# A change to a kernel

A Trainium2 kernel in Tile for eight cores. Each change is traced through the code before it is run; then its result is given, and at the end why.

## The inputs

From the reference program:

~~~python
kernel_name = 'mk_flamingo_gated_d1_seqx_r8_c419df'
~~~

The reference program's inputs, by name, type and shape, before any split over the cores:

~~~text
x: bfloat16 [8, 256, 128]
ctx_1024: bfloat16 [8, 512, 128]
g_xattn: bfloat16 [1]
g_ffn: bfloat16 [1]
L0_xattn_ln_gamma: bfloat16 [128]
L0_xattn_ln_beta: bfloat16 [128]
L0_xattn_w_q: bfloat16 [128, 1024]
L0_xattn_w_kv: bfloat16 [128, 2048]
L0_xattn_w_out: bfloat16 [1024, 128]
L0_xattn_b_out: bfloat16 [128]
L0_xattn_gate: bfloat16 [1]
L0_ffn_gate_w: bfloat16 [128, 8]
L0_ffn_w1: bfloat16 [8, 128, 512]
L0_ffn_w2: bfloat16 [8, 512, 128]
~~~

## The kernel

This version passes the check below.

~~~python
import math
from concourse import bass, mybir
from concourse.libnrt import PhysicalAddress, get_dma_mask_from_physical, logical_to_physical_core_id
_AX = ("core_a", "core_b", "hbm")
F32 = mybir.dt.float32
BF = mybir.dt.bfloat16
I32 = mybir.dt.int32
ACT = mybir.ActivationFunctionType
ALU = mybir.AluOpType
ENG = mybir.EngineType
X = mybir.AxisListType.X
def input_shard_spec():
    return {"x": (_AX, None, None), "ctx_1024": (_AX, None, None)}
def kernel(tc, ins, outs):
    nc = tc.nc
    out = outs[0]
    V, S, G, T = nc.vector, nc.scalar, nc.gpsimd, nc.tensor
    NP = 8
    CAP = 160.0
    EPS = 1e-5
    with (
        tc.manual_schedule(engines={ENG.PE, ENG.Activation, ENG.DVE}),
        tc.sbuf_pool(name="const", bufs=1) as cp,
        tc.sbuf_pool(name="work", bufs=3) as wp,
        tc.psum_pool(name="ps_j", bufs=4) as psj,
    ):
        S.preload_act_table_set("natural_log_exp_and_others")
        x_sb = cp.tile([128, 2, 128], BF, name="x_sb")
        ctx_sb = cp.tile([128, 4, 128], BF, name="ctx_sb")
        wqa = cp.tile([128, 256], BF, name="wqa")
        wqb = cp.tile([128, 768], BF, name="wqb")
        wka = cp.tile([128, 256], BF, name="wka")
        wkb = cp.tile([128, 768], BF, name="wkb")
        wv = cp.tile([128, 1024], BF, name="wv")
        wo = cp.tile([128, 8, 128], BF, name="wo")
        w1 = cp.tile([128, 8, 512], BF, name="w1")
        w2 = cp.tile([128, 8, 4, 128], BF, name="w2")
        gw = cp.tile([128, 8], BF, name="gw")
        gb = cp.tile([128, 2], BF, name="gb")
        bcol = cp.tile([128, 1], BF, name="bcol")
        gta = cp.tile([128, 2], BF, name="gta")
        gtf = cp.tile([128, 1], BF, name="gtf")
        nc.sync.dma_start(out=x_sb[:], in_=ins["x"][0].rearrange("(p q) d -> p q d", q=2))
        nc.scalar.dma_start(out=ctx_sb[:], in_=ins["ctx_1024"][0].rearrange("(p k) d -> p k d", k=4))
        nc.sync.dma_start(out=wka[:], in_=ins["L0_xattn_w_kv"][:, 0:256])
        nc.scalar.dma_start(out=gb[:, 0:1], in_=ins["L0_xattn_ln_gamma"][:].unsqueeze(1))
        nc.sync.dma_start(out=gb[:, 1:2], in_=ins["L0_xattn_ln_beta"][:].unsqueeze(1))
        nc.sync.dma_start(out=wqa[:], in_=ins["L0_xattn_w_q"][:, 0:256])
        nc.sync.dma_start(out=wv[:], in_=ins["L0_xattn_w_kv"][:, 1024:2048])
        nc.sync.dma_start(out=wkb[:], in_=ins["L0_xattn_w_kv"][:, 256:1024])
        nc.sync.dma_start(out=wqb[:], in_=ins["L0_xattn_w_q"][:, 256:1024])
        nc.sync.dma_start(out=wo[:], in_=ins["L0_xattn_w_out"].rearrange("(c p) d -> p c d", p=128))
        nc.sync.dma_start(out=w1[:], in_=ins["L0_ffn_w1"].rearrange("e d f -> d e f"))
        nc.sync.dma_start(out=w2[:], in_=ins["L0_ffn_w2"].rearrange("e (p c) d -> p e c d", c=4))
        ident = cp.tile([128, 128], BF, name="ident")
        tri = cp.tile([128, 128], BF, name="tri")
        ones = cp.tile([128, 256], BF, name="ones")
        onef = cp.tile([128, 1], F32, name="onef")
        gg = cp.tile([128, 18], BF, name="gg")
        gxg = cp.tile([128, 18], BF, name="gxg")
        gf = cp.tile([128, 9], F32, name="gf")
        gfx = cp.tile([128, 9], F32, name="gfx")
        bcc = cp.tile([128, 1], F32, name="bcc")
        bcb = cp.tile([128, 128], BF, name="bcb")
        warm = cp.tile([128, 512], BF, name="warm")
        wgt = cp.tile([128, 2, 8], F32, name="wgt")
        eps1 = cp.tile([128, 1], F32, name="eps1")
        eps2 = cp.tile([128, 1], F32, name="eps2")
        every = cp.tile([128, 8, 256], BF, name="every")
        allc = cp.tile([128, 8, 8], BF, name="allc")
        rmask = cp.tile([128, 8, 8], BF, name="rmask")
        vaug = cp.tile([128, 4, 16, 66], BF, name="vaug")
        V.memset(ones[:], 1.0)
        V.memset(warm[:], 0.0)
        V.memset(eps1[:], EPS)
        V.memset(eps2[:], EPS * EPS)
        V.memset(onef[:], 1.0)
        V.memset(vaug[:, :, :, 64:65], 1.0)
        V.memset(gf[:, 8:9], 1.0 / 128)
        G.dma_start(out=gta[:, 0:1], in_=ins["g_xattn"][:].partition_broadcast(128))
        G.dma_start(out=gta[:, 1:2], in_=ins["L0_xattn_gate"][:].partition_broadcast(128))
        G.affine_select(out=ident[:], in_=ones[:, 0:128], compare_op=ALU.is_equal, fill=0.0, base=0, pattern=[[-1, 128]], channel_multiplier=1)
        G.dma_start(out=bcol[:], in_=ins["L0_xattn_b_out"][:].unsqueeze(1))
        G.dma_start(out=gw[:], in_=ins["L0_ffn_gate_w"][:, :])
        G.dma_start(out=gtf[:], in_=ins["g_ffn"][:].partition_broadcast(128))
        pid = nc.partition_id()
        tabd = nc.inline_tensor(_rank_table(), name="rank_table")
        G.dma_start(out=rmask[:].rearrange("p r e -> p (r e)"), in_=tabd[bass.ds(pid, 1), :].rearrange("a b -> (a b)").partition_broadcast(128))
        def warmup(n, cols=512):
            d = psj.tile([128, 512], F32, name="wu", tag="pj")
            for i in range(n):
                T.matmul(d[:, 0:cols], ones[:, 0:128], warm[:, 0:cols], start=True, stop=True)
        warmup(5)
        ctxT = cp.tile([128, 512], BF, name="ctxT")
        tp = psj.tile([128, 4, 128], BF, name="tp", tag="pj")
        for k in range(4):
            T.transpose(tp[:, k, :], ctx_sb[:, k, :], ident[:])
        st = cp.tile([128, 2, 6], F32, name="st")
        mv = cp.tile([128, 2, 2], F32, name="mv")
        r1 = cp.tile([128, 2], F32, name="r1")
        xh = cp.tile([128, 2, 128], BF, name="xh")
        xc = cp.tile([128, 2, 128], BF, name="xc")
        for q in range(2):
            V.bn_stats(st[:, q, :], x_sb[:, q, :])
        for q in range(2):
            V.bn_aggr(mv[:, q, :], st[:, q, :])
        S.activation(r1[:], mv[:, :, 1], ACT.Ln, bias=eps2[:], scale=1.0 + EPS)
        S.activation(r1[:], r1[:], ACT.Exp, scale=-0.5)
        S.copy(ctxT[:], tp[:].rearrange("p a b -> p (a b)"))
        gbf = cp.tile([128, 2], F32, name="gbf")
        for q in range(2):
            V.tensor_scalar(xh[:, q, :], x_sb[:, q, :], mv[:, q, 0:1], r1[:, q:q + 1], op0=ALU.subtract, op1=ALU.mult)
        V.tensor_copy(gbf[:], gb[:])
        for q in range(2):
            G.tensor_scalar(xc[:, q, :], x_sb[:, q, :], mv[:, q, 0:1], None, op0=ALU.subtract)
        tga = cp.tile([128, 2], F32, name="tga")
        tgf = cp.tile([128, 1], F32, name="tgf")
        gx = cp.tile([128, 1], F32, name="gx")
        def tanh(dst, src):
            S.activation(dst[:], src[:], ACT.Exp, scale=2.0)
            S.activation(dst[:], dst[:], ACT.Ln, bias=onef[:])
            S.activation(dst[:], dst[:], ACT.Exp, scale=-1.0)
            G.tensor_scalar(dst[:], dst[:], -2.0, 1.0, op0=ALU.mult, op1=ALU.add)
        tanh(tga, gta)
        G.tensor_tensor(gx[:], tga[:, 0:1], tga[:, 1:2], op=ALU.mult)
        for q in range(2):
            ks = slice(q * 64, q * 64 + 64)
            G.affine_select(out=tri[ks].rearrange("p (a b) -> p a b", a=2), in_=ones[ks, 0:128].rearrange("p (a b) -> p a b", a=2), compare_op=ALU.is_ge, fill=0.0, base=-q, pattern=[[1, 2], [2, 64]], channel_multiplier=-2)
        G.iota(wgt[:], pattern=[[0, 2], [-1, 8]], base=8, channel_multiplier=0, allow_small_or_imprecise_dtypes=True)
        G.memset(allc[:], 0.0)
        wsa = cp.tile([128, 8, 64], F32, name="wsa")
        wsb = cp.tile([128, 8, 32], F32, name="wsb")
        woc = cp.tile([128, 8, 128], BF, name="woc")
        G.tensor_tensor(wsa[:], wo[:, :, 0:64], wo[:, :, 64:128], op=ALU.add)
        a, b, n = wsa, wsb, 32
        while n >= 1:
            G.tensor_tensor(b[:, :, 0:n], a[:, :, 0:n], a[:, :, n:2 * n], op=ALU.add)
            a, b, n = b, a, n // 2
        G.tensor_scalar(a[:, :, 0:1], a[:, :, 0:1], 1.0 / 128, None, op0=ALU.mult)
        wof = cp.tile([128, 8, 128], F32, name="wof")
        G.tensor_tensor(wof[:], wo[:], a[:, :, 0:1].to_broadcast([128, 8, 128]), op=ALU.subtract)
        G.tensor_scalar(woc[:], wof[:], gx[:], None, op0=ALU.mult)
        G.memset(every[:], 0.0)
        xT = cp.tile([128, 256], BF, name="xT")
        qT = cp.tile([128, NP, 256], BF, name="qT")
        kT = cp.tile([128, NP, 512], BF, name="kT")
        recall = cp.tile([128, NP, 2, 2, 1], F32, name="recall")
        aTall = cp.tile([128, NP, 2, 128], BF, name="aTall")
        x2 = cp.tile([128, 2, 128], F32, name="x2")
        xcT = cp.tile([128, 256], BF, name="xcT")
        xr = cp.tile([128, 256], BF, name="xr")
        woT = cp.tile([128, 8, 128], BF, name="woT")
        wgg = cp.tile([128, 8, 18], BF, name="wgg")
        pts, pvs, ats = {}, {}, {}
        def proj_k(p, ev=None):
            a = psj.tile([128, 512], F32, name="kq", tag="pj")
            w = wka[:, p * 128:(p + 1) * 128] if p < 2 else wkb[:, (p - 2) * 128:(p - 1) * 128]
            T.matmul(a[:], w, ctxT[:], start=True, stop=True)
            (ev or V.tensor_copy)(kT[:, p, :], a[:])
        def proj_q(p, n=2, ev=None):
            b = psj.tile([128, n, 256], F32, name="qq", tag="pj")
            for i in range(n):
                r = p + i
                w = wqa[:, r * 128:(r + 1) * 128] if r < 2 else wqb[:, (r - 2) * 128:(r - 1) * 128]
                T.matmul(b[:, i], w, xT[:], start=True, stop=True)
            (ev or V.tensor_copy)(qT[:, p:p + n, :], b[:])
        def proj_v(j, kk):
            a = psj.tile([128, 2, 4, 64], F32, name="vv", tag="pj")
            for i in range(2):
                k = kk * 2 + i
                T.matmul(a[:, i], ctxT[:, k * 128:(k + 1) * 128], wv[:, j * 256:j * 256 + 256], start=True, stop=True)
            V.tensor_copy(vaug[:, kk * 2:kk * 2 + 2, j * 4:j * 4 + 4, 0:64], a[:])
        with (
            tc.psum_pool(name="ps_s", bufs=2) as pss,
        ):
            def smm(p, kh):
                sc = pss.tile([128, 2, 2, 256], F32, name="sc", tag="sc")
                for i in range(2):
                    kc = kh * 2 + i
                    for h in range(2):
                        T.matmul(sc[:, h, i, :], kT[h * 64:h * 64 + 64, p, kc * 128:(kc + 1) * 128], qT[h * 64:h * 64 + 64, p, :], start=True, stop=True)
                pts[p, kh] = sc
            def sexp(p, kh):
                pt = wp.tile([128, 2, 2, 256], BF, name="pt", tag="pt", bufs=5)
                S.activation(pt[:], pts[p, kh][:], ACT.Exp, scale=0.125)
                pts[p, kh] = pt
            def pvmm(p, kh):
                if kh == 0:
                    pvs[p] = psj.tile([128, 2, 2, 65], F32, name="pv", tag="pj")
                pv, pt = pvs[p], pts[p, kh]
                for i in range(2):
                    kc = kh * 2 + i
                    for h in range(2):
                        for q in range(2):
                            first = kh == 0 and i == 0 and h == 0 and q == 0
                            T.matmul(pv[:, q, h, :], pt[:, h, i, q * 128:(q + 1) * 128], vaug[:, kc, 2 * p + h, 0:65], start=first, stop=(kc == 3), skip_group_check=True)
            def norm(p):
                pv = pvs[p]
                V.reciprocal(recall[:, p], pv[:, :, :, 64:65])
                at = wp.tile([128, 2, 2, 64], BF, name="at", tag="at")
                V.tensor_tensor(at[:], pv[:, :, :, 0:64], recall[:, p].to_broadcast([128, 2, 2, 64]), op=ALU.mult)
                ats[p] = at
            def outp(p, copy=True):
                at = ats[p]
                ta = psj.tile([128, 2, 128], BF, name="ta", tag="pj")
                for q in range(2):
                    T.transpose(ta[:, q, :], at[:, q, :, :].rearrange("p h d -> p (h d)"), ident[:])
                if copy:
                    V.tensor_copy(aTall[:, p], ta[:])
                ats[p] = ta
            def outT(opT, p):
                if p < 0:
                    for q in range(2):
                        T.matmul(opT[:].rearrange("p (h q j) -> p q h j", h=2, q=2)[:, q], xc[:, q, :], ident[:].rearrange("p (h j) -> p h j", h=2), start=(q == 0), stop=False, skip_group_check=True)
                else:
                    T.matmul(opT[:], woc[:, p, :], aTall[:, p].rearrange("p a b -> p (a b)"), start=False, stop=(p == NP - 1), skip_group_check=True)
            def evx(opT, q):
                S.activation(xcT[:, q * 128:(q + 1) * 128], opT[:, q * 128:(q + 1) * 128], ACT.Identity, bias=bcc[:])
            def logits(lg, p):
                for q in range(2):
                    if p < 0:
                        T.matmul(lg[:, q, :], bcb[:], gxg[:], start=(q == 0), stop=False, skip_group_check=True)
                        T.matmul(lg[:, q, :], xr[:, q * 128:(q + 1) * 128], gg[:], start=False, stop=False, skip_group_check=True)
                    else:
                        T.matmul(lg[:, q, :], aTall[:, p, q, :], wgg[:, p, :], start=False, stop=(p == NP - 1), skip_group_check=True)
            def small():
                gm = psj.tile([128, 9], F32, name="gm", tag="pj")
                T.matmul(gm[:, 0:8], ones[:, 0:128], gw[:], start=True, stop=True)
                T.matmul(gm[:, 8:9], ones[:, 0:128], bcol[:], start=True, stop=True)
                V.scalar_tensor_tensor(gf[:, 0:8], gm[:, 0:8], -1.0 / 128, gw[:], op0=ALU.mult, op1=ALU.add)
                V.scalar_tensor_tensor(bcc[:], gm[:, 8:9], -1.0 / 128, bcol[:], op0=ALU.mult, op1=ALU.add)
                G.tensor_copy(gg[:, 0:9], gf[:])
                G.tensor_tensor(gg[:, 9:18], gf[:], gg[:, 0:9], op=ALU.subtract)
                G.tensor_scalar(gfx[:], gf[:], gx[:], None, op0=ALU.mult)
                G.tensor_copy(gxg[:, 0:9], gfx[:])
                G.tensor_tensor(gxg[:, 9:18], gfx[:], gxg[:, 0:9], op=ALU.subtract)
                G.tensor_scalar(bcc[:], bcc[:], gx[:], None, op0=ALU.mult)
                G.tensor_copy(bcb[:], bcol[:].to_broadcast([128, 128]))
            warmup(1)
            tx = psj.tile([128, 2, 128], BF, name="tx", tag="pj")
            for q in range(2):
                T.transpose(tx[:, q, :], xh[:, q, :], ident[:])
            V.tensor_scalar(xT[:].rearrange("p (h q j) -> p q h j", h=2, q=2), tx[:].rearrange("p q (h j) -> p q h j", h=2), gbf[:, 0:1], gbf[:, 1:2], op0=ALU.mult, op1=ALU.add)
            proj_k(0, S.copy)
            txr = pss.tile([128, 2, 128], BF, name="txr", tag="sc")
            for q in range(2):
                T.transpose(txr[:, q, :], x_sb[:, q, :], ident[:])
            S.copy(xr[:].rearrange("p (h q j) -> p q h j", h=2, q=2), txr[:].rearrange("p q (h j) -> p q h j", h=2))
            proj_q(0, 1)
            proj_k(1, None)
            smm(0, 0)
            sexp(0, 0)
            proj_q(1, 1)
            proj_v(0, 0)
            smm(0, 1)
            sexp(0, 1)
            proj_v(0, 1)
            proj_k(2)
            small()
            def wot(i):
                tw = psj.tile([128, 4, 128], BF, name="tw", tag="pj")
                for c in range(4):
                    T.transpose(tw[:, c, :], wo[:, i * 4 + c, :], ident[:])
                V.tensor_copy(woT[:, i * 4:i * 4 + 4, :], tw[:])
            def wog():
                wp_ = psj.tile([128, 8, 18], F32, name="wp_", tag="pj")
                for c in range(8):
                    T.matmul(wp_[:, c, :], woT[:, c, :], gxg[:], start=(c == 0), stop=True, skip_group_check=True)
                wf = cp.tile([128, 8, 9], F32, name="wf")
                V.tensor_reduce(wf[:], wp_[:].rearrange("p c (h e) -> p c e h", h=2), axis=X, op=ALU.add)
                G.tensor_copy(wgg[:, :, 0:9], wf[:])
                G.tensor_tensor(wgg[:, :, 9:18], wf[:], wgg[:, :, 0:9], op=ALU.subtract)
            before = {1: [lambda: proj_k(4)], 2: [lambda: proj_k(5)], 3: [lambda: proj_k(6)], 4: [lambda: proj_k(7)], 5: [lambda: wot(0)], 6: [lambda: wot(1)]}
            after = {
                0: [lambda: proj_v(1, 0), lambda: proj_k(3), lambda: proj_q(3, 1, S.copy)],
                1: [lambda: proj_v(1, 1), lambda: proj_q(4, 1, S.copy)],
                2: [lambda: proj_v(2, 0), lambda: proj_q(5, 1, S.copy)],
                3: [lambda: proj_v(2, 1), lambda: proj_q(6, 1, S.copy)],
                4: [lambda: proj_v(3, 0), lambda: proj_q(7, 1)],
                5: [lambda: proj_v(3, 1)],
                6: [wog, lambda: tanh(tgf, gtf)],
            }
            for p in range(NP - 1):
                smm(p + 1, 0)
                sexp(p + 1, 0)
                smm(p + 1, 1)
                if p == 0:
                    proj_q(2, 1)
                sexp(p + 1, 1)
                if p > 0:
                    outp(p - 1)
                for f in before.get(p, []):
                    f()
                pvmm(p, 0)
                pvmm(p, 1)
                norm(p)
                for f in after.get(p, []):
                    f()
            p = NP - 1
            pvmm(p, 0)
            pvmm(p, 1)
            outp(p - 1, False)
            lg = psj.tile([128, 2, 18], F32, name="lg", tag="pj")
            g1 = cp.tile([128, NP * 4], F32, name="g1")
            g2 = cp.tile([128, NP * 4], F32, name="g2")
            good = cp.tile([128, 1], F32, name="good")
            ngood = cp.tile([1, 1], I32, name="ngood")
            rcf = recall[:].rearrange("p a b c d -> p (a b c d)")
            pv = pvs[p]
            V.reciprocal(recall[:, p], pv[:, :, :, 64:65])
            tas, tz = [], []
            for q in range(2):
                at = wp.tile([128, 2, 64], BF, name="at", tag="at")
                V.tensor_tensor(at[:], pv[:, q, :, 0:64], recall[:, p, q].to_broadcast([128, 2, 64]), op=ALU.mult)
                tas.append(at)
                if q == 0:
                    V.tensor_scalar(g1[:], rcf, 1e-30, None, op0=ALU.is_ge)
            S.copy(aTall[:, p - 1], ats[p - 1][:])
            opT = psj.tile([128, 256], F32, name="opT", tag="pj")
            for i in range(-1, 4):
                outT(opT, i)
            for q in range(2):
                ta = pss.tile([128, 128], BF, name="ta", tag="sc")
                T.transpose(ta[:], tas[q][:].rearrange("p h d -> p (h d)"), ident[:])
                tz.append(ta)
                outT(opT, 4 + q)
            V.scalar_tensor_tensor(g2[:], rcf, 1e30, g1[:], op0=ALU.is_le, op1=ALU.mult, accum_out=good[:])
            for q in range(2):
                V.tensor_copy(aTall[:, p, q], tz[q][:])
            gp = psj.tile([1, 1], F32, name="gp", tag="pj")
            T.matmul(gp[:], good[:], onef[:], start=True, stop=True)
            S.copy(ngood[:], gp[:])
            outT(opT, 6)
            outT(opT, p)
            evx(opT, 0)
            for i in range(-1, 3):
                logits(lg, i)
            flag = nc.values_load(ngood[:], min_val=0, max_val=128 * NP * 4, skip_runtime_bounds_check_because="the value is only compared, never used as an address")
            with tc.If(flag < 128 * NP * 4):
                _exact_attention(tc, nc, cp, pss, NP, qT, kT, vaug, ident, aTall)
                for i in range(-1, NP):
                    outT(opT, i)
                    if i < 3:
                        logits(lg, i)
                evx(opT, 0)
            evx(opT, 1)
        with (
            tc.psum_pool(name="ps_h", bufs=3) as psh,
            tc.psum_pool(name="ps_y", bufs=1) as psy,
        ):
            st2 = cp.tile([128, 2, 6], F32, name="st2")
            mv2 = cp.tile([128, 2, 2], F32, name="mv2")
            r2 = cp.tile([128, 2], F32, name="r2")
            lv = cp.tile([128, 2], F32, name="lv")
            lgs = cp.tile([128, 2, 9], F32, name="lgs")
            mx = cp.tile([128, 2, 1], F32, name="mx")
            ls = cp.tile([128, 2, 8], F32, name="ls")
            eq = cp.tile([128, 2, 8], F32, name="eq")
            m2 = cp.tile([128, 2, 1], F32, name="m2")
            oh = cp.tile([128, 2, 8], BF, name="oh")
            ohf = cp.tile([128, 2, 8], F32, name="ohf")
            xm = cp.tile([128, 8, 128], BF, name="xm")
            cnt = cp.tile([128, 8], BF, name="cnt")
            om = cp.tile([128, 8, 8], F32, name="om")
            off = cp.tile([128, 1, 8], F32, name="off")
            pe = cp.tile([128, 2, 8], F32, name="pe")
            pr = cp.tile([128, 2], F32, name="pr")
            rt = cp.tile([128, 2], F32, name="rt")
            rs = cp.tile([128, 2], F32, name="rs")
            lw = cp.tile([128, 2], F32, name="lw")
            ps_ = cp.tile([128, 2, 8], F32, name="ps_")
            pos = cp.tile([128, 2, 1], F32, name="pos")
            wt = cp.tile([128, 2], F32, name="wt")
            yacc = cp.tile([128, 1, 128], F32, name="yacc")
            y = cp.tile([128, 2, 128], BF, name="y")
            NS = 16
            DVE_RELU = (5, 7, 11)
            hbs, yps, yts = {}, {}, {}
            def mm1(h, s):
                q, e = divmod(s, 8)
                for c in range(4):
                    T.matmul(h[:, c, :], w1[:, e, c::4], xm[:, e, :] if q else xcT[:, 0:128], start=True, stop=True)
            def ffn1(s):
                h = psh.tile([128, 4, 128], F32, name="h", tag="h")
                mm1(h, s)
                hb = wp.tile([128, 4, 128], BF, name="hb", tag="hb", bufs=6)
                if s in DVE_RELU:
                    V.tensor_scalar_max(hb[:], h[:], 0.0)
                else:
                    S.activation(hb[:], h[:], ACT.Relu)
                hbs[s] = hb
            def ffn2(s):
                e = s % 8
                if s == 0:
                    yts[0] = psy.tile([128, 4, 128], F32, name="yp", tag="yp")
                elif s == 8:
                    yts[2] = psj.tile([128, 128], F32, name="yj", tag="pj")
                elif s == 4:
                    yts[1] = psj.tile([128, 4, 128], F32, name="yj", tag="pj")
                dst = yts[s // 4][:, s % 4, :] if s < 8 else yts[2][:]
                for c in range(4):
                    T.matmul(dst, hbs[s][:, c, :], w2[:, e, c, :], start=(c == 0 and s in (0, 4, 8)), stop=(c == 3), skip_group_check=True)
            def comb4(t, eng):
                z = wp.tile([128, 4, 128], BF, name="z", tag="z", bufs=3)
                q, b = divmod(t, 2)
                V.tensor_tensor(z[:], yts[t][:], ohf[:, q, b * 4:b * 4 + 4].unsqueeze(2).to_broadcast([128, 4, 128]), op=ALU.mult)
                eng.tensor_tensor(z[:, 0:2], z[:, 0:2], z[:, 2:4], op=ALU.add)
                eng.tensor_tensor(z[:, 0], z[:, 0], z[:, 1], op=ALU.add)
                return z
            tx2 = psj.tile([128, 2, 128], BF, name="tx2", tag="pj")
            ffn1(0)
            ffn1(1)
            for i in range(3, NP):
                logits(lg, i)
            for q in range(2):
                T.transpose(tx2[:, q, :], xcT[:, q * 128:(q + 1) * 128], ident[:])
            V.tensor_reduce(lgs[:], lg[:].rearrange("p q (h e) -> p q e h", h=2), axis=X, op=ALU.add)
            V.reduce_max(mx[:], lgs[:, :, 0:8], axis=X)
            V.tensor_tensor(ls[:], lgs[:, :, 0:8], mx[:].to_broadcast([128, 2, 8]), op=ALU.subtract)
            V.scalar_tensor_tensor(eq[:], ls[:], 0.0, wgt[:], op0=ALU.is_ge, op1=ALU.mult)
            V.reduce_max(m2[:], eq[:], axis=X)
            V.tensor_tensor(oh[:], wgt[:], m2[:].to_broadcast([128, 2, 8]), op=ALU.is_equal)
            V.bn_stats(st2[:, 0, :], tx2[:, 0, :])
            V.tensor_tensor(ohf[:], wgt[:], m2[:].to_broadcast([128, 2, 8]), op=ALU.is_equal)
            V.bn_stats(st2[:, 1, :], tx2[:, 1, :])
            V.bn_aggr(mv2[:, 0, :], st2[:, 0, :])
            V.bn_aggr(mv2[:, 1, :], st2[:, 1, :])
            ffn1(2)
            ffn2(0)
            ffn1(3)
            ffn2(1)
            ffn1(4)
            cn = psj.tile([128, 8], F32, name="cn", tag="pj")
            for q in range(2):
                T.matmul(cn[:], ones[:, 0:128], oh[:, q, :], start=(q == 0), stop=(q == 1))
            V.tensor_copy(cnt[:], cn[:])
            V.tensor_scalar(x2[:, 0, :], tx2[:, 0, :], lgs[:, 0, 8:9], None, op0=ALU.add)
            with tc.collective(replica_groups=[list(range(8))], shared_outs=[allc[:]], sems=1) as cc:
                inc = cc.remote_dma_broadcast_einops(allc[:], cnt[:], remote_sem=cc.sems[0], repeat="R p c -> S p R c")
                cc.wait_inc(cc.sems[0], inc, acquire=[allc[:]])
            ffn2(2)
            S.activation(lv[:], mv2[:, :, 1], ACT.Ln, bias=eps1[:])
            S.activation(r2[:], lv[:], ACT.Exp, scale=-0.5)
            G.tensor_scalar(rt[:], r2[:], tgf[:], None, op0=ALU.mult)
            ffn1(5)
            mks = []
            def masks(b):
                mk = psj.tile([128, 4, 128], F32, name="mk", tag="pj")
                for e in range(4):
                    T.matmul(mk[:, e, :], oh[:, 1, b * 4 + e:b * 4 + e + 1].to_broadcast([128, 128]), ident[:], start=(e == 0), stop=(e == 3), skip_group_check=True)
                mks.append(mk)
            def masked(b):
                V.tensor_tensor(xm[:, b * 4:b * 4 + 4, :], mks[b][:], xcT[:, 128:256].unsqueeze(1).to_broadcast([128, 4, 128]), op=ALU.mult)
            masks(0)
            ffn2(3)
            cu = psj.tile([128, 2, 8], F32, name="cu", tag="pj")
            for q in range(2):
                T.matmul(cu[:, q, :], tri[:], oh[:, q, :], start=(q == 0), stop=False, skip_group_check=True)
            T.matmul(cu[:, 1, :], ones[:, 0:128], oh[:, 0, :], start=False, stop=True, skip_group_check=True)
            ffn1(6)
            V.tensor_scalar(x2[:, 1, :], tx2[:, 1, :], lgs[:, 1, 8:9], None, op0=ALU.add)
            masked(0)
            for s in range(7, NS):
                ffn1(s)
                if s == 7:
                    masks(1)
                ffn2(s - 3)
                if s == 8:
                    for q in range(2):
                        S.activation(pe[:, q, :], ls[:, q, :], ACT.Exp, scale=r2[:, q:q + 1], accum_out=pr[:, q:q + 1])
                    masked(1)
                    z0 = comb4(0, G)
                    V.tensor_tensor(om[:], allc[:], rmask[:], op=ALU.mult)
                    V.tensor_reduce(off[:, 0, :], om[:].rearrange("p r e -> p e r"), axis=X, op=ALU.add)
                if s == 10:
                    z1 = comb4(1, G)
                    V.reciprocal(rs[:], pr[:])
                    V.tensor_tensor(ps_[:], cu[:], off[:].to_broadcast([128, 2, 8]), op=ALU.add)
                    V.tensor_tensor(lw[:], rs[:], rt[:], op=ALU.mult)
                    V.tensor_tensor(ps_[:], ps_[:], ohf[:], op=ALU.mult)
                    V.reduce_sum(pos[:], ps_[:], axis=X)
                    V.scalar_tensor_tensor(wt[:], pos[:, :, 0], CAP, lw[:], op0=ALU.is_le, op1=ALU.mult)
                    V.scalar_tensor_tensor(yacc[:, 0, :], z0[:, 0], wt[:, 0:1], x2[:, 0, :], op0=ALU.mult, op1=ALU.add)
                if s == 13:
                    V.scalar_tensor_tensor(y[:, 0, :], z1[:, 0], wt[:, 0:1], yacc[:, 0, :], op0=ALU.mult, op1=ALU.add)
            for s in range(NS - 3, NS):
                ffn2(s)
            V.scalar_tensor_tensor(y[:, 1, :], yts[2][:], wt[:, 1:2], x2[:, 1, :], op0=ALU.mult, op1=ALU.add)
        with tc.collective(replica_groups=[list(range(8))], shared_outs=[every[:]], sems=2) as cc:
            for hf in range(2):
                hs = slice(hf * 64, hf * 64 + 64)
                for arm in tc.SwitchCoreId([mybir.EngineType.Pool], n=128):
                    r = arm.logical % 8
                    dst = logical_to_physical_core_id(arm.logical - r)
                    pa = PhysicalAddress.from_phys(dst)
                    mask = get_dma_mask_from_physical(int(arm) % 128, dst)
                    for q in range(2):
                        cc.remote_dma(every[hs, r, q * 128:(q + 1) * 128], y[q * 64:q * 64 + 64, hf, :], remote_sem=cc.sems[hf], pid=pa.pnc, routing_id=pa.rid, dma_engine_mask=mask)
                    if r == 0:
                        total = 0
                        for rr in range(8):
                            src = logical_to_physical_core_id(arm.logical + rr)
                            total += 2 * bin(get_dma_mask_from_physical(src, dst)).count("1")
                        cc.wait_inc(cc.sems[hf], total, acquire=[every[hs]])
                nc.sync.dma_start(out=out[:, hf * 128:(hf + 1) * 128, :].rearrange("r (p q) d -> p r (q d)", q=2), in_=every[hs])
def _exact_attention(tc, nc, cp, pss, NP, qT, kT, vaug, ident, aTall):
    V, S, T = nc.vector, nc.scalar, nc.tensor
    kp = cp.tile([128, 512], BF, name="f_kp")
    qp = cp.tile([128, 256], BF, name="f_qp")
    vp = cp.tile([128, 4, 2, 66], BF, name="f_vp")
    at = cp.tile([128, 2, 2, 64], BF, name="f_at")
    mx = cp.tile([128, 1], F32, name="f_mx")
    rl = cp.tile([128, 1], F32, name="f_rl")
    pf = cp.tile([128, 4, 128], BF, name="f_pf")
    pT = cp.tile([128, 4, 128], BF, name="f_pT")
    with tc.For_i(0, NP) as i:
        V.tensor_copy(kp[:], kT[:, bass.ds(i, 1), :].rearrange("p a b -> p (a b)"))
        V.tensor_copy(qp[:], qT[:, bass.ds(i, 1), :].rearrange("p a b -> p (a b)"))
        V.tensor_copy(vp[:, :, :, 0:65], vaug[:, :, bass.ds(i * 2, 2), 0:65])
        for q in range(2):
            for h in range(2):
                hs = slice(h * 64, h * 64 + 64)
                sc = pss.tile([128, 512], F32, name="f_sc", tag="sc")
                T.matmul(sc[:], qp[hs, q * 128:(q + 1) * 128], kp[hs, :], start=True, stop=True)
                V.reduce_max(mx[:], sc[:], axis=X)
                V.tensor_scalar_mul(mx[:], mx[:], -0.125)
                S.activation(pf[:].rearrange("p a b -> p (a b)"), sc[:], ACT.Exp, bias=mx[:], scale=0.125)
                tp = pss.tile([128, 4, 128], BF, name="f_tp", tag="sc")
                for k in range(4):
                    T.transpose(tp[:, k, :], pf[:, k, :], ident[:])
                V.tensor_copy(pT[:], tp[:])
                pv = pss.tile([128, 65], F32, name="f_pv", tag="sc")
                for k in range(4):
                    T.matmul(pv[:], pT[:, k, :], vp[:, k, h, 0:65], start=(k == 0), stop=(k == 3))
                V.reciprocal(rl[:], pv[:, 64:65])
                V.tensor_scalar(at[:, q, h, :], pv[:, 0:64], rl[:], None, op0=ALU.mult)
        ta = pss.tile([128, 2, 128], BF, name="f_ta", tag="sc")
        for q in range(2):
            T.transpose(ta[:, q, :], at[:, q, :, :].rearrange("p h d -> p (h d)"), ident[:])
        V.tensor_copy(aTall[:, bass.ds(i, 1), :, :].rearrange("p a b c -> p (a b) c"), ta[:])
def _rank_table():
    import ml_dtypes
    import numpy as np
    t = np.zeros((8, 64), ml_dtypes.bfloat16)
    for r in range(8):
        t[r, : r * 8] = 1.0
    return t
~~~

## The check

Each version is built for the chip and then run in the instruction-level simulator with its race detector on. The run must end, and the outputs must be finite and agree with the reference within bounds. A version can fail by a data race, a semaphore race, a deadlock, NaN or inf, wrong values, a read of memory that it has not written, or a refusal by the build. The simulator fills memory that was never written with NaN and refuses most reads of bytes that still belong to an earlier tile. Tile gives a tile its slot at its first write; tiles of one tag take their slots in the order in which the code first writes them, while other ready work may be reordered; a deadlock over slots is found when the kernel is built.

## Change 1, to the kernel above

~~~diff
--- before.py
+++ after.py
@@ -374,7 +374,7 @@
             yacc = cp.tile([128, 1, 128], F32, name="yacc")
             y = cp.tile([128, 2, 128], BF, name="y")
             NS = 16
-            DVE_RELU = (5, 7, 11)
+            DVE_RELU = (6, 9)
             hbs, yps, yts = {}, {}, {}
             def mm1(h, s):
                 q, e = divmod(s, 8)
@@ -434,6 +434,16 @@
             for q in range(2):
                 T.matmul(cn[:], ones[:, 0:128], oh[:, q, :], start=(q == 0), stop=(q == 1))
             V.tensor_copy(cnt[:], cn[:])
+            mks = []
+            def masks(b):
+                mk = psj.tile([128, 4, 128], F32, name="mk", tag="pj")
+                for e in range(4):
+                    T.matmul(mk[:, e, :], oh[:, 1, b * 4 + e:b * 4 + e + 1].to_broadcast([128, 128]), ident[:], start=(e == 0), stop=(e == 3), skip_group_check=True)
+                mks.append(mk)
+            def masked(b):
+                V.tensor_tensor(xm[:, b * 4:b * 4 + 4, :], mks[b][:], xcT[:, 128:256].unsqueeze(1).to_broadcast([128, 4, 128]), op=ALU.mult)
+            masks(0)
+            masked(0)
             V.tensor_scalar(x2[:, 0, :], tx2[:, 0, :], lgs[:, 0, 8:9], None, op0=ALU.add)
             with tc.collective(replica_groups=[list(range(8))], shared_outs=[allc[:]], sems=1) as cc:
                 inc = cc.remote_dma_broadcast_einops(allc[:], cnt[:], remote_sem=cc.sems[0], repeat="R p c -> S p R c")
@@ -443,45 +453,36 @@
             S.activation(r2[:], lv[:], ACT.Exp, scale=-0.5)
             G.tensor_scalar(rt[:], r2[:], tgf[:], None, op0=ALU.mult)
             ffn1(5)
-            mks = []
-            def masks(b):
-                mk = psj.tile([128, 4, 128], F32, name="mk", tag="pj")
-                for e in range(4):
-                    T.matmul(mk[:, e, :], oh[:, 1, b * 4 + e:b * 4 + e + 1].to_broadcast([128, 128]), ident[:], start=(e == 0), stop=(e == 3), skip_group_check=True)
-                mks.append(mk)
-            def masked(b):
-                V.tensor_tensor(xm[:, b * 4:b * 4 + 4, :], mks[b][:], xcT[:, 128:256].unsqueeze(1).to_broadcast([128, 4, 128]), op=ALU.mult)
-            masks(0)
             ffn2(3)
             cu = psj.tile([128, 2, 8], F32, name="cu", tag="pj")
             for q in range(2):
                 T.matmul(cu[:, q, :], tri[:], oh[:, q, :], start=(q == 0), stop=False, skip_group_check=True)
             T.matmul(cu[:, 1, :], ones[:, 0:128], oh[:, 0, :], start=False, stop=True, skip_group_check=True)
             ffn1(6)
-            V.tensor_scalar(x2[:, 1, :], tx2[:, 1, :], lgs[:, 1, 8:9], None, op0=ALU.add)
-            masked(0)
             for s in range(7, NS):
                 ffn1(s)
                 if s == 7:
                     masks(1)
+                    masked(1)
+                    V.tensor_scalar(x2[:, 1, :], tx2[:, 1, :], lgs[:, 1, 8:9], None, op0=ALU.add)
                 ffn2(s - 3)
                 if s == 8:
                     for q in range(2):
                         S.activation(pe[:, q, :], ls[:, q, :], ACT.Exp, scale=r2[:, q:q + 1], accum_out=pr[:, q:q + 1])
-                    masked(1)
+                if s == 9:
                     z0 = comb4(0, G)
                     V.tensor_tensor(om[:], allc[:], rmask[:], op=ALU.mult)
+                    V.reciprocal(rs[:], pr[:])
                     V.tensor_reduce(off[:, 0, :], om[:].rearrange("p r e -> p e r"), axis=X, op=ALU.add)
                 if s == 10:
                     z1 = comb4(1, G)
-                    V.reciprocal(rs[:], pr[:])
                     V.tensor_tensor(ps_[:], cu[:], off[:].to_broadcast([128, 2, 8]), op=ALU.add)
                     V.tensor_tensor(lw[:], rs[:], rt[:], op=ALU.mult)
                     V.tensor_tensor(ps_[:], ps_[:], ohf[:], op=ALU.mult)
                     V.reduce_sum(pos[:], ps_[:], axis=X)
                     V.scalar_tensor_tensor(wt[:], pos[:, :, 0], CAP, lw[:], op0=ALU.is_le, op1=ALU.mult)
+                if s == 13:
                     V.scalar_tensor_tensor(yacc[:, 0, :], z0[:, 0], wt[:, 0:1], x2[:, 0, :], op0=ALU.mult, op1=ALU.add)
-                if s == 13:
                     V.scalar_tensor_tensor(y[:, 0, :], z1[:, 0], wt[:, 0:1], yacc[:, 0, :], op0=ALU.mult, op1=ALU.add)
             for s in range(NS - 3, NS):
                 ffn2(s)
~~~

### Trace

1. Hunks in order.
 - `DVE_RELU` goes from (5, 7, 11) to (6, 9): this sets which engine reads each `h` bank and writes each `hb`.
 - `mks`, `masks`, `masked` and the calls `masks(0)`, `masked(0)` move up to just after `V.tensor_copy(cnt[:], cn[:])`: tag `pj`, `xm[:, 0:4]`.
 - The old definitions and calls go. The write of `x2[:, 1, :]` and `masked(1)` move to s == 7. `comb4(0, G)`, `om` and `off` move from s == 8 to s == 9, and `rs` from s == 10 to s == 9. `yacc` moves from s == 10 to s == 13.

2. Names. Is `mks` or `masks` used before it is defined? The first use is `masks(0)`, right below the moved definitions, and the second is in the loop. `mks[0]` and `mks[1]` are appended in that order, so `masked(b)` finds its tile.

3. Inputs of the earlier `masks(0)`/`masked(0)`. The matmuls take `oh[:, 1, ...]` as stationary operand and `ident`. `oh` is written by `V.tensor_tensor(oh[:], wgt[:], ...)`, well above, and the `cn` matmul just before already reads it. `masked(0)` reads `xcT[:, 128:256]`, written by `evx(opT, 1)` before this block, which the `tx2` transpose also reads. Both inputs exist. One PSUM input and one SBUF input on VectorE is legal.

4. Slots of `pj`, four banks. First writes now run `opT`, `gp`, `lg`, `tx2`, `cn`, `mk0`, `cu`, `mk1`, `yts[1]`, `yts[2]`. Can one of them wait for a release that lies behind it?
 - `opT` is last read by `evx(opT, 1)`, and `gp` by `S.copy(ngood[:], gp[:])`; both precede this block.
 - `lg` is last read by the `tensor_reduce` into `lgs`, an SBUF tile. The moved `x2[:, 1, :]` line reads `lgs` and so does not hold `lg`.
 - At `mk0`: `tx2`, `cn` and perhaps `lg` are held, at most three, so a bank is available.
 - At `cu`: `lg` and `cn` are both released by earlier VectorE lines.
 - At `mk1` (s = 7): `tx2` and `cu` are held; `mk0` is released by `masked(0)`, before the loop. Free.
 - At `yts[1]`, first written by `ffn2(4)` in the same trip after `mk1`: held are `tx2`, `cu`, `mk1`, at most three; the fourth is free. The longer life of `tx2` therefore fits even before `x2[:, 1, :]` runs.
 - At `yts[2]`, `ffn2(8)` at s = 11: `cu` and `yts[1]` were read at s = 10, and `tx2` and `mk1` are gone.

5. Engine order as a cycle. TensorE at s = 7 runs `ffn1(7)`, `masks(1)`, `ffn2(4)`; VectorE runs relu 6, issued before the loop, then `masked(1)`, `x2`. Relu 6 needs only `ffn1(6)`, already issued. At s = 9 TensorE runs `ffn1(9)`, then `ffn2(6)`, which needs `hb` 6 from VectorE, issued before the loop. Relu 9 needs `ffn1(9)`, whose `xm[:, 1]` comes from `masked(0)`. `ffn1(12)` needs a free bank of tag `h`, such as that of `h` 9, read by relu 9 ahead of `om`; no wait points backward. `hb` with six slots: tile 15 replaces 9, read by `ffn2(9)` at s = 12.

6. `xm` readers. s = 8..11 read entries 0..3 from `masked(0)`; s = 12..15 read 4..7 from `masked(1)` at s = 7. Every entry is written first.

7. The collective. Do the moved lines change its count? `cnt` is still written before `remote_dma_broadcast_einops`, and `wait_inc(cc.sems[0], inc, ...)` is untouched. VectorE first waits on `allc` at `om`, now one trip later. No core's broadcast of `cnt` depends on that line, so cores cannot block one another there.

8. Later moves. `yts[0]` is complete after `ffn2(3)`, before the loop, so `comb4(0)` at s = 9 reads all four experts. `yts[1]` ends with `ffn2(7)` at s = 10, just before `comb4(1)`. `pr` is written at s = 8 by `accum_out`, and `rs` reads it at s = 9, ahead of `lw`. `off` is ready before `ps_`. `yacc` at s = 13 reads `z0`; tag `z` has three slots and only two tiles, so `z0` survives. `y[:, 0]` follows `yacc`. `x2[:, 1]` is consumed only by the last line.

9. Ordering across engines. The Trainium skill says that the DRAIN after each VectorE op does not make a same-engine read-after-write safe and that two engines may not access one bank and quadrant at the same time; all moved operands are Tile tiles with tracked accesses, each PSUM tile in its own bank, and no untracked access is added.

10. Weighing. The arithmetic keeps the same operands and formulas, and relu on VectorE is `tensor_scalar_max(hb[:], h[:], 0.0)`, equal in value. The riskiest change is `tx2` held across `mk1` and `yts[1]`; step 4 closes it because `lg`, `cn` and `mk0` are already released. Forecast: it passes.

Verdict before the run: it passes the check (chance of passing: 95 in 100).

### Result

The version passed the check.

## Why change 1 passed

A near version read memory that it had not written, or went out of bounds:

~~~text
concourse.bass_interp.WorkerFailure: Worker process crashed during simulation: 1 (exit code 1), 2 (exit code 1), 3 (exit code 1), 4 (exit code 1), 5 (exit code 1), 6 (exit code 1), 7 (exit code 1), 8 (exit code 1)
Worker 1 raised RuntimeError: Attempt to read data for psum tensor yj_1001 (id: 97) accessed memory that's potentially conflicting with
- mk_946 (line 439, id: 91)
(The other workers' errors are in this exception's `raised`, and on stderr.)
~~~

From that version to this one:

~~~diff
--- before.py
+++ after.py
@@ -475,4 +475,5 @@
                     V.reciprocal(rs[:], pr[:])
                     V.tensor_reduce(off[:, 0, :], om[:].rearrange("p r e -> p e r"), axis=X, op=ALU.add)
+                if s == 10:
                     z1 = comb4(1, G)
                     V.tensor_tensor(ps_[:], cu[:], off[:].to_broadcast([128, 2, 8]), op=ALU.add)
~~~

The place that could most easily break is the read of `yts[1]` by `z1 = comb4(1, G)`. `ffn2(s - 3)` fills `yts[1]` one slice per trip: `ffn2(4)` at s = 7, then `ffn2(5)`, `ffn2(6)`, and `ffn2(7)` at s = 10. Only after the last are all four experts written. `comb4` reads `yts[t][:]` whole, and here it stands after `ffn2(s - 3)` under `if s == 10:`, so the fourth slice exists.

The near version lacks that line. `z1 = comb4(1, G)` then falls into the `if s == 9:` block, after `ffn2(6)`. Slice 3 has not been written and its bytes still carry an earlier tile of the same tag. The message names exactly this: a read of `yj_1001` that conflicts with `mk_946`. Which of the two `mk` tiles that is, the message does not say; likely the first, whose bank had been released by `masked(0)`.

The rule comes from the check's text and the message: most reads of bytes that still belong to an earlier tile are refused, and this one is. `comb4(0, G)` may move to s == 9 because `yts[0]` ended with `ffn2(3)`, before the loop. The kernel before the change also had `z1` under `if s == 10:`.

The trace in hindsight. Step 8 decided it: it places the end of `yts[1]` at `ffn2(7)`, s = 10, just before `comb4(1)`, the order whose loss breaks the near version. Recounted, 10 - 3 = 7 and the four slices come from s = 7 to 10. Step 4's slot order also holds: at most `tx2`, `cu` and `mk1` stand when `yts[1]` is first written, within `bufs=4`, and the build found no deadlock. Step 5's span for `hb` holds too: `hb` 15 replaces 9 with six slots. The pass settles these for the simulator; a run on a chip is not run.

To carry over. When combining steps are moved between trips of a software-pipelined loop, count for each the trip whose matmul writes the last slice of the tile it reads whole, and check that its guard is not an earlier trip.
